# A change to a kernel

A Trainium2 kernel in Tile. Each change is traced through the code before it is run; then its result is given, and at the end why.

## The inputs

From the reference program:

~~~python
kernel_name = 'mk_adj_preln_d2_adj_512_5e125e'
~~~

The reference program's inputs, by name, type and shape:

~~~text
x: float32 [128, 128, 512]
adj: float32 [128, 128, 128]
L0_gnn_W1: float32 [1024, 512]
L0_gnn_b1: float32 [1024]
L0_gnn_gamma: float32 [1024]
L0_gnn_beta: float32 [1024]
L0_gnn_W2: float32 [512, 1024]
L0_gnn_b2: float32 [512]
L1_gnn_W: float32 [512, 1024]
~~~

## The kernel

This version passes the check below.

~~~python
from contextlib import ExitStack
import concourse.bass as bass
import concourse.tile as tile
from concourse import mybir
from concourse._compat import with_exitstack
FP = mybir.dt.float32
FR = mybir.dt.float32r
AF = mybir.ActivationFunctionType
ALU = mybir.AluOpType
AX = mybir.AxisListType
PSUM = bass.MemoryType.PSUM
DRAM = bass.MemoryType.DRAM
EPS_LN = 1e-5
EPS_DEG = 1e-6
TINY = 1.1754943508222875e-38
DOWN = 1.0 - 2.0**-13
ONE_UP = 1.0 + 2.0**-12
@with_exitstack
def gnn_kernel(
    ctx: ExitStack,
    tc: tile.TileContext,
    x: bass.AP,
    adj: bass.AP,
    w1t: bass.AP,
    b1: bass.AP,
    gamma: bass.AP,
    beta: bass.AP,
    w2t: bass.AP,
    b2: bass.AP,
    wt: bass.AP,
    out: bass.AP,
):
    nc = tc.nc
    N, C, D = x.shape
    DH = w1t.shape[1]
    P = 128
    B = 32
    Q = P // B
    KD, KH = D // P, DH // P
    assert C == P and D == 512 and DH == 2 * D
    ADD, SUB, MUL, MAX, AND = ALU.add, ALU.subtract, ALU.mult, ALU.max, ALU.bitwise_and
    copy = nc.scalar.activation
    HALVES = slice(0, 512), slice(512, 1024)
    const = ctx.enter_context(tc.tile_pool(name="const", bufs=1))
    left = ctx.enter_context(tc.tile_pool(name="left", bufs=1))
    pool = ctx.enter_context(tc.tile_pool(name="pool", bufs=1))
    dram = ctx.enter_context(tc.tile_pool(name="dram", bufs=3, space=DRAM))
    psum = ctx.enter_context(tc.tile_pool(name="psum", bufs=6, space=PSUM))
    def bank(name):
        return psum.tile([P, 512], FP, tag="w", name=name)
    def small_bank(name):
        return psum.tile([P, 512], FP, tag="n", name=name, bufs=2)
    b1_bc = const.tile([P, DH], FP, name="b1_bc")
    b2_bc = const.tile([P, D], FP, name="b2_bc")
    c0 = const.tile([P, D], FP, name="c0")
    gb = const.tile([P, 2, KH], FP, name="gb")
    eps = const.tile([P, 1], FP, name="eps")
    eps_root = const.tile([P, 1], FP, name="eps_root")
    nc.vector.memset(eps, EPS_LN)
    class Half:
        def __init__(self, name):
            self.name = name
            self.raw = const.tile([P, KD, 512], FP, tag=name + "d", name=name + "r")
            self.h, self.l = (const.tile([P, KD, 512], FP, tag=name + m, name=name + m).bitcast(FR)
                              for m in "hl")
            self.d = None
        def up(self, i, eng=nc.scalar):
            t = self.raw[:, 2 * i : 2 * i + 2]
            if eng is nc.scalar:
                copy(t, t, AF.Copy, scale=4096.0)
            else:
                eng.tensor_scalar(t, t, 4096.0, None, MUL)
        def high(self, i):
            c = slice(2 * i, 2 * i + 2)
            copy(self.h[:, c], self.raw[:, c], AF.Copy, scale=DOWN / 4096.0)
        def low(self, i):
            c = slice(2 * i, 2 * i + 2)
            nc.vector.scalar_tensor_tensor(self.l[:, c], self.h[:, c], -4096.0, self.raw[:, c], MUL, ADD)
        def rest(self, i, eng=nc.vector):
            if self.d is None:
                self.d = const.tile([P, KD, 512], FP, tag=self.name + "d", name=self.name + "d").bitcast(FR)
            c = slice(2 * i, 2 * i + 2)
            eng.tensor_tensor(self.d[:, c], self.l[:, c], self.h[:, c], SUB)
    w1, w2, w3 = ([Half(f"w{n}{i}") for i in range(2)] for n in (1, 2, 3))
    def load_w1(half, i):
        src = w1t.rearrange("(k p) h -> p k h", p=P)
        c = slice(2 * i, 2 * i + 2)
        nc.sync.dma_start(out=w1[half].raw[:, c], in_=src[:, c, HALVES[half]])
    def load_w2(half):
        src = w2t.rearrange("(j k a) o -> j a k o", j=Q, a=B)
        for j in range(Q):
            nc.sync.dma_start(out=w2[half].raw[B * j : B * (j + 1)],
                              in_=src[j, :, KD * half : KD * (half + 1)])
    def load_w3(half):
        src = wt.rearrange("(n j k a) o -> n j a k o", n=2, j=Q, a=B)
        for j in range(Q):
            nc.sync.dma_start(out=w3[half].raw[B * j : B * (j + 1)], in_=src[1 - half, j])
    def scale_w2(k, eng):
        t = w2[k // KD].raw[:, k % KD]
        if eng is nc.scalar:
            copy(t, t, AF.Copy, scale=vector_of(1, k))
        else:
            eng.tensor_scalar(t, t, vector_of(1, k), None, MUL)
    def load_bias(dst, src):
        nc.sync.dma_start(out=dst, in_=src.partition_broadcast(P))
    def load_affine():
        for j in range(Q):
            for i, v in enumerate((beta, gamma)):
                nc.gpsimd.dma_start(
                    out=gb[B * j : B * (j + 1), i].rearrange("a (l m) -> a l m", m=2),
                    in_=v.rearrange("(l a) (j m) -> j a l m", a=B, j=Q)[j])
        nc.gpsimd.tensor_scalar(gb[:, 1], gb[:, 1], 4096.0, None, MUL)
    def vector_of(i, k):
        c = 2 * (k % 4) + k // 4
        return gb[:, i, c : c + 1]
    BETA = []
    def beta_row(k):
        if not BETA:
            BETA.append(bank("pc"))
        nc.tensor.matmul(BETA[0], vector_of(0, k).to_broadcast([P, P]), w2[k // KD].raw[:, k % KD],
                         start=(k == 0), stop=(k == KH - 1))
    def beta_out():
        nc.vector.tensor_copy(c0, BETA[0])
    X, ADJ, ADJB, ANT = {}, {}, {}, {}
    def load_blocks(dst, src, queue=nc.sync):
        for j in range(Q):
            queue.dma_start(
                out=dst[B * j : B * (j + 1)].rearrange("b (i a) -> b i a", a=B),
                in_=src.rearrange("(i b) (j a) -> j b i a", b=B, a=B)[j],
            )
    def load_x(g):
        X[g] = pool.tile([P, D], FP, tag="x", name="x_t", bufs=6)
        nc.sync.dma_start(out=X[g], in_=x[g])
    def load_adj(g):
        ADJ[g] = pool.tile([P, P], FP, tag="adj", name="adj_t", bufs=2)
        nc.sync.dma_start(out=ADJ[g], in_=adj[g])
    def load_adjb(g, queue=nc.sync):
        ADJB[g] = pool.tile([P, P], FP, tag="adjb", name="adjb", bufs=2)
        load_blocks(ADJB[g], adj[g], queue)
    NM, SD, RS = {}, {}, {}
    def centre(key, sums, width):
        NM[key] = nm = pool.tile([P, 1], FP, tag=f"nm{key[0]}", name="nm", bufs=2)
        copy(nm, sums, AF.Copy, scale=-1.0 / width)
    def spread(key, src, junk, width):
        ss = pool.tile([P, 1], FP, tag=f"ss{key[0]}", name="ss", bufs=2)
        copy(junk, src, AF.Square, bias=NM[key], accum_out=ss)
        SD[key] = sd = pool.tile([P, 1], FP, tag=f"sd{key[0]}", name="sd", bufs=2)
        copy(sd, ss, AF.Sqrt, bias=eps, scale=1.0 / width)
    def sums(key, src, junk, width, func=AF.Identity):
        sm = pool.tile([P, 1], FP, tag=f"sm{key[0]}", name="sm", bufs=2)
        copy(junk, src, func, accum_out=sm)
        centre(key, sm, width)
    def scales(g, kind):
        key = kind, g
        RS[key] = rs = pool.tile([P, 2], FP, tag=f"rs{kind}", name="rs", bufs=2)
        nc.vector.reciprocal(rs[:, 0:1], SD.pop(key))
        nc.vector.tensor_tensor(rs[:, 1:2], NM.pop(key), rs[:, 0:1], MUL)
    def normalise(key, dst, src, func):
        rs = RS.pop(key)
        copy(dst, src, func, bias=rs[:, 1:2], scale=rs[:, 0:1])
    SB, HT, S, DN, H0, Z, PZ = ({} for _ in range(7))
    def mean_operator(g):
        a = ADJ.pop(g)
        deg = pool.tile([P, 1], FP, tag="deg", name="deg", bufs=2)
        nc.vector.tensor_reduce(deg, a, AX.X, ADD)
        nc.vector.tensor_scalar(deg, deg, EPS_DEG, None, MAX)
        nc.vector.reciprocal(deg, deg)
        nc.vector.tensor_scalar(a, a, deg, None, MUL)
        ADJ[g] = a
    def mean_out(g):
        ANT[g] = trip_out(ADJ.pop(g), "an")
    def mean_in(g):
        d = ANT[g]
        ANT[g] = pool.tile([P, P], FP, tag="anb", name="anb")
        load_blocks(ANT[g], d)
    def mean_transpose(g):
        anb = ANT[g]
        ANT[g] = pool.tile([P, P], FP, tag="ant", name="ant", bufs=2)
        nc.vector.transpose(ANT[g], anb)
    def incidence(g):
        HT[g] = at = pool.tile([P, P], FP, tag="ht", name="adjt")
        nc.vector.transpose(at, ADJB.pop(g))
        SB[g] = sb = pool.tile([P, P + 1], FP, tag="sb", name="sb")
        nc.vector.tensor_copy(sb[:, P : P + 1], at[:, 0:1])
        nc.vector.tensor_scalar(at, at, 0.0, None, ALU.not_equal)
        cnt = pool.tile([P, 1], FP, tag="cnt", name="cnt", bufs=2)
        nc.vector.tensor_reduce(cnt, at, AX.X, ADD)
        nc.vector.tensor_scalar(cnt, cnt, 1.0, None, MAX)
        nc.vector.reciprocal(cnt, cnt)
        nc.vector.tensor_scalar(sb[:, :P], at, cnt, None, MUL)
    def node_matrix(g):
        ps = small_bank("ps_s")
        nc.tensor.matmul(ps[:, : P + 1], HT.pop(g), SB.pop(g), start=True, stop=True)
        S[g] = pool.tile([P, P], FP, tag="s", name="s", bufs=4)
        copy(S[g], ps[:, :P], AF.Copy)
        inv = pool.tile([P, 1], FP, tag="inv", name="inv", bufs=2)
        w = ps[:, P : P + 1]
        nc.vector.tensor_scalar(inv, w, TINY, None, MAX)
        nc.vector.reciprocal(inv, inv)
        DN[g] = dn = pool.tile([P, 2], FP, tag="dinv", name="dinv", bufs=6)
        nc.vector.scalar_tensor_tensor(dn[:, 0:1], w, 0.0, inv, ALU.is_gt, MUL)
        nc.vector.tensor_scalar(dn[:, 1:2], dn[:, 0:1], ONE_UP, None, MUL)
    def x_sums(g, tag="B"):
        H0[g] = pool.tile([P, D], FP, tag=tag, name="h0")
        sums((1, g), X[g], H0[g], D)
        spread((1, g), X[g], H0[g], D)
    def x_norm(g):
        normalise((1, g), H0[g], X[g], AF.Relu)
    def residual(g, eng=nc.gpsimd):
        eng.tensor_tensor(X[g], X[g], H0[g], ADD)
        eng.tensor_tensor(X[g], X[g], b2_bc, ADD)
    def conv1_nodes(g):
        PZ[g] = z = small_bank("pz")
        for k in range(KD):
            nc.tensor.matmul(z[:, k * P : (k + 1) * P], H0[g][:, k * P : (k + 1) * P], S[g],
                             start=True, stop=True)
    def conv1_high(g, early=False):
        if early:
            z = [left.tile([P, KD, P], FP, tag=f"h{i}", name="z") for i in (1, 2, 3)]
        else:
            z = left.tile([P, 3, KD, P], FP, tag="z", name="z")
            z = [z[:, i] for i in range(3)]
        z = [v.bitcast(FR) for v in z]
        h, l, d = (v.rearrange("p k c -> p (k c)") for v in z)
        pz = PZ.pop(g)
        copy(h, pz, AF.Copy, scale=DOWN)
        Z[g] = [lambda k, v=v: v[:, k, :] for v in z]
        def low():
            nc.vector.tensor_tensor(l, pz, h, SUB)
        def rest():
            nc.vector.scalar_tensor_tensor(d, h, 2.0**-12, l, MUL, SUB)
        PZ[g] = low, rest
    def conv1_low(g):
        PZ[g][0]()
    def conv1_rest(g):
        PZ.pop(g)[1]()
    def product(left, halves, main, name, between=None):
        kk = KD * len(halves)
        def right(m, k):
            return getattr(halves[k // KD], "hld"[m])[:, k % KD, :]
        pm, pd = bank(name + "m"), bank(name + "d")
        for i in range(2):
            for k in range(kk):
                nc.tensor.matmul(pm, left[i](k), right(i, k), start=(i == 0 and k == 0),
                                 stop=(i == 1 and k == kk - 1))
        main(pm)
        if between:
            between()
        for k in range(kk):
            nc.tensor.matmul(pd, left[2](k), right(2, k), start=(k == 0),
                             stop=(k == kk - 1), skip_group_check=True)
        return pd
    R, PR, NT, N_LEFT, G, PG, PY, H3, H3T, H_LEFT, GB, PB, OP = ({} for _ in range(13))
    def conv1_weights(g, half):
        PR[g, half] = product(Z[g], w1[half : half + 1], lambda pm: PY.update({(g, half): pm}), "r")
    def conv1_main(g, half):
        if half == 0:
            R[g] = pool.tile([P, DH], FP, tag="r", name="r")
        copy(R[g][:, HALVES[half]], PY.pop((g, half)), AF.Copy, scale=DN[g][:, 1:2])
    def conv1_out(g, half, eng=nc.gpsimd):
        cols = HALVES[half]
        r, dn = R[g][:, cols], DN[g]
        nc.vector.scalar_tensor_tensor(r, PR.pop((g, half)), dn[:, 0:1], r, MUL, ADD)
        eng.tensor_tensor(r, r, b1_bc[:, cols], ADD)
    def inner_sums(g):
        sums((2, g), R[g], R[g], DH, AF.Relu)
        spread((2, g), R[g], pool.tile([P, DH], mybir.dt.bfloat16, tag="hbt", name="junk"), DH)
    def inner_norm(g):
        normalise((2, g), R[g], R[g], AF.Identity)
    def trip_out(src, name):
        d = dram.tile(list(src.shape), FP, tag=name + "d", name=name + "_scratch")
        nc.sync.dma_start(out=d, in_=src)
        return d
    def trip_in(d, tag, name):
        width = d.shape[1]
        t = (left if tag == "t2" else pool).tile([P, Q, width // P, B], FP, tag=tag, name=name + "b")
        for j in range(Q):
            nc.sync.dma_start(out=t[B * j : B * (j + 1)].rearrange("b i k a -> b i (k a)"),
                              in_=d.rearrange("(i b) (j e) -> j b i e", b=B, j=Q)[j])
        return t
    def turned(t, tag, name):
        nt = left.tile([P, t.shape[2], P], FP, tag=tag, name=name + "t")
        nc.vector.transpose(nt.rearrange("p k (i b) -> p k i b", b=B),
                            t.rearrange("p i k a -> p k i a"))
        return nt
    def inner_out(g):
        NT[g] = trip_out(R.pop(g), "n")
    def inner_in(g):
        NT[g] = trip_in(NT[g], "t2", "n")
    SPLIT = {}
    def split_high(key, a, tags):
        h, l, d = ([list(a.shape), FP, tag, key[0] + m] for tag, m in zip(tags, "hld"))
        def part(shape, dtype, tag, name):
            return left.tile(shape, dtype, tag=tag, name=name).bitcast(FR)
        h = part(*h)
        copy(h, a, AF.Copy, scale=DOWN)
        def low(eng=nc.gpsimd):
            SPLIT[key] = part(*l)
            eng.tensor_tensor(SPLIT[key], a, h, SUB)
        def rest():
            low = SPLIT.pop(key)
            t = part(*d)
            nc.vector.scalar_tensor_tensor(t, h, 2.0**-12, low, MUL, SUB)
            return [lambda k, v=v: v[:, k, :] for v in (h, low, t)]
        return low, rest
    def inner_turn(g):
        NT[g] = turned(NT[g], "t1", "n")
    def inner_high(g):
        NT[g] = split_high(("n", g), NT[g], ("t3", "t2", "t1"))
    def inner_low(g, *eng):
        NT[g][0](*eng)
    def inner_rest(g):
        N_LEFT[g] = NT.pop(g)[1]()
    def conv2_weights(g, between):
        PG[g] = product(N_LEFT.pop(g), w2, lambda pm: PY.update({g: pm}), "g", between)
    def conv2_main(g):
        G[g] = t = pool.tile([P, D], FP, tag="A", name="g")
        copy(t, PY.pop(g), AF.Copy, scale=ONE_UP)
    def conv2_weights_out(g):
        nc.vector.tensor_tensor(G[g], PG.pop(g), G[g], ADD)
    def conv2_bias(g, eng=nc.gpsimd):
        eng.tensor_tensor(G[g], G[g], c0, ADD)
    def conv2_nodes(g):
        PY[g] = py = small_bank("py")
        nc.tensor.matmul(py, S.pop(g), G.pop(g), start=True, stop=True)
    def conv2_out(g):
        nc.vector.scalar_tensor_tensor(X[g], PY.pop(g), DN.pop(g)[:, 0:1], X[g], MUL, ADD)
    def layer1_sums(g):
        H3[g] = pool.tile([P, D], FP, tag="A", name="h3")
        sums((3, g), X[g], H3[g], D)
        spread((3, g), X[g], H3[g], D)
    def layer1_norm(g):
        normalise((3, g), H3[g], X[g], AF.Relu)
    def layer1_trip_out(g):
        H3T[g] = trip_out(H3.pop(g), "h")
    def layer1_trip_in(g):
        H3T[g] = trip_in(H3T[g], "hbt", "h")
    def layer1_turn(g):
        H3T[g] = turned(H3T[g], "h1", "h")
    def layer1_high(g):
        H3T[g] = split_high(("h", g), H3T[g], ("h2", "h3", "h1"))
    def layer1_low(g, *eng):
        H3T[g][0](*eng)
    def layer1_rest(g):
        H_LEFT[g] = H3T.pop(g)[1]()
    def layer1_mean(g):
        GB[g] = t = pool.tile([P, D], FP, tag="B", name="gb_t")
        PB[g] = product(H_LEFT[g], w3[:1],
                        lambda pm: copy(t, pm, AF.Copy, scale=ONE_UP), "b")
    def layer1_mean_out(g):
        nc.vector.tensor_tensor(GB[g], PB.pop(g), GB[g], ADD)
    def layer1_self(g):
        OP[g] = product(H_LEFT.pop(g), w3[1:], lambda pm: PB.update({g: pm}), "a")
    def layer1_self_main(g):
        o = pool.tile([P, D], FP, tag="A", name="o")
        copy(o, PB.pop(g), AF.Copy, scale=ONE_UP)
        OP[g] = o, OP[g]
    def aggregate(g):
        nc.tensor.matmul(OP[g][1], ANT.pop(g), GB.pop(g), start=False, stop=True,
                         skip_group_check=True)
    def finish(g):
        o, pd = OP.pop(g)
        nc.vector.tensor_tensor(o, pd, o, ADD)
        nc.vector.scalar_tensor_tensor(X[g], o, 0.0, X[g], MAX, ADD)
        nc.sync.dma_start(out=out[g], in_=X.pop(g))
    def step(s, extra={}, done=()):
        def do(f, g, *a):
            if 0 <= g < N and f not in done:
                f(g, *a)
            for x in extra.get(f.__name__ + "".join(map(str, a)), ()):
                x()
        def between():
            do(aggregate, s - 3)
        do(layer1_low, s - 3)
        do(conv2_bias, s - 2)
        do(conv1_weights, s, 0)
        do(conv1_main, s, 0)
        do(conv1_out, s, 0)
        do(layer1_rest, s - 3)
        do(residual, s + 1)
        do(mean_operator, s - 2)
        do(mean_out, s - 2)
        do(conv1_weights, s, 1)
        do(conv1_main, s, 1)
        do(conv1_out, s, 1)
        do(conv2_nodes, s - 2)
        do(conv2_out, s - 2)
        do(inner_turn, s - 1)
        do(conv1_nodes, s + 1)
        do(layer1_sums, s - 2)
        do(inner_high, s - 1)
        do(inner_low, s - 1)
        do(scales, s - 2, 3)
        do(mean_in, s - 2)
        do(conv1_high, s + 1)
        do(layer1_mean, s - 3)
        do(layer1_norm, s - 2)
        do(layer1_trip_out, s - 2)
        do(conv1_low, s + 1)
        do(conv1_rest, s + 1)
        do(layer1_mean_out, s - 3)
        do(layer1_self, s - 3)
        do(inner_sums, s)
        do(inner_rest, s - 1)
        do(layer1_trip_in, s - 2)
        do(layer1_self_main, s - 3)
        do(scales, s, 2)
        do(incidence, s + 2)
        do(inner_norm, s)
        do(inner_out, s)
        if 0 <= s - 1 < N:
            conv2_weights(s - 1, between)
        else:
            between()
        do(finish, s - 3)
        do(load_adjb, s + 4)
        do(load_adj, s - 1)
        do(inner_in, s)
        do(load_x, s + 3)
        do(x_sums, s + 2)
        do(layer1_turn, s - 2)
        do(scales, s + 2, 1)
        do(conv2_main, s - 1)
        do(x_norm, s + 2)
        do(conv2_weights_out, s - 1)
        do(layer1_high, s - 2)
        do(mean_transpose, s - 2)
        do(node_matrix, s + 2)
    def head():
        copy(eps_root, eps, AF.Sqrt)
        load_x(0)
        load_adjb(0, nc.scalar)
        for half in range(2):
            for i in range(2):
                load_w1(half, i)
        load_affine()
        load_x(1)
        load_adjb(1)
        load_bias(b1_bc, b1)
        for half in range(2):
            load_w2(half)
        load_bias(b2_bc, b2)
        load_x(2)
        load_adjb(2)
        load_adj(0)
        x_sums(0)
        w1[0].up(0)
        w1[0].high(0)
        scales(0, 1)
        x_norm(0)
        w1[0].up(1)
        w1[0].high(1)
        incidence(0)
        w1[0].low(0)
        node_matrix(0)
        conv1_nodes(0)
        w1[0].low(1)
        w1[1].up(0)
        w1[1].high(0)
        w1[0].rest(0)
        conv1_high(0)
        conv1_low(0)
        conv1_rest(0)
        w1[0].rest(1)
        w1[1].up(1)
        w1[1].high(1)
        w1[1].low(0)
        x_sums(1, "A")
        scales(1, 1)
        w1[1].low(1)
        incidence(1)
        x_norm(1)
        conv1_weights(0, 0)
        conv1_main(0, 0)
        for k in range(2):
            beta_row(k)
            scale_w2(k, nc.scalar)
        w1[1].rest(0)
        w1[1].rest(1)
        node_matrix(1)
        conv1_nodes(1)
        conv1_weights(0, 1)
        conv1_high(1, True)
        conv1_low(1)
        conv1_rest(1)
        conv1_main(0, 1)
        for k in range(2, 4):
            beta_row(k)
        conv1_weights(1, 0)
        conv1_out(0, 0, nc.vector)
        for k in range(2, 4):
            scale_w2(k, nc.vector)
        for i in range(2):
            w2[0].high(i)
        conv1_out(0, 1, nc.vector)
        load_adjb(3)
        load_w3(0)
        load_w3(1)
        for k in range(4, 8):
            beta_row(k)
        conv1_weights(1, 1)
        inner_sums(0)
        w2[0].low(0)
        w2[0].low(1)
        residual(0)
        for k in range(4, 6):
            scale_w2(k, nc.vector)
        scales(0, 2)
        inner_norm(0)
        inner_out(0)
        for k in range(6, 8):
            scale_w2(k, nc.vector)
        incidence(2)
        x_sums(2)
        scales(2, 1)
        w2[1].high(0)
        w2[1].low(0)
        x_norm(2)
        node_matrix(2)
        conv1_nodes(2)
        w2[1].high(1)
        w2[1].low(1)
        conv1_high(2)
        conv1_low(2)
        conv1_rest(2)
        conv1_main(1, 0)
        conv1_main(1, 1)
        beta_out()
        inner_in(0)
        load_x(3)
        load_adjb(4)
        load_x(4)
        load_adjb(5)
        inner_turn(0)
        inner_high(0)
        w3[0].up(0)
        w3[0].high(0)
        conv1_out(1, 0, nc.vector)
        inner_low(0, nc.vector)
        conv1_out(1, 1, nc.vector)
        conv1_weights(2, 0)
        conv1_weights(2, 1)
        for i in range(2):
            w2[0].rest(i)
        residual(1)
        inner_sums(1)
        w2[1].rest(0)
        scales(1, 2)
        inner_norm(1)
        inner_out(1)
        w3[0].up(1)
        w3[0].high(1)
        w2[1].rest(1)
        inner_rest(0)
        conv2_weights(0, lambda: None)
        residual(2)
        incidence(3)
        x_sums(3)
        scales(3, 1)
        x_norm(3)
        node_matrix(3)
        conv1_nodes(3)
        conv2_main(0)
        conv2_weights_out(0)
        conv2_bias(0, nc.vector)
        conv2_nodes(0)
        conv1_high(3, True)
        conv1_main(2, 0)
        conv1_main(2, 1)
        conv1_low(3)
        conv1_rest(3)
        conv1_weights(3, 0)
        conv1_weights(3, 1)
        inner_in(1)
        conv2_out(0)
        conv1_out(2, 0, nc.vector)
        layer1_sums(0)
        inner_turn(1)
        conv1_out(2, 1, nc.vector)
        inner_high(1)
        scales(0, 3)
        inner_low(1, nc.vector)
        layer1_norm(0)
        layer1_trip_out(0)
        w3[0].low(0)
        w3[1].up(0)
        w3[1].high(0)
        inner_rest(1)
        conv2_weights(1, lambda: None)
        inner_sums(2)
        w3[0].low(1)
        scales(2, 2)
        conv2_main(1)
        inner_norm(2)
        conv2_weights_out(1)
        conv2_bias(1, nc.vector)
        conv2_nodes(1)
        conv2_out(1)
        inner_out(2)
        layer1_trip_in(0)
        mean_operator(0)
        mean_out(0)
        load_adj(1)
        w3[1].low(0)
        w3[1].up(1)
        w3[1].high(1)
        w3[1].low(1)
        residual(3)
        incidence(4)
        x_sums(4)
        scales(4, 1)
        layer1_turn(0)
        layer1_high(0)
        layer1_low(0, nc.vector)
        x_norm(4)
        node_matrix(4)
        layer1_rest(0)
        w3[0].rest(0)
        w3[0].rest(1)
        inner_in(2)
        mean_in(0)
        w3[1].rest(0)
        w3[1].rest(1)
        mean_transpose(0)
        load_adjb(6)
        load_x(5)
    with tc.manual_schedule():
        head()
        step(3, done=(conv1_weights, conv2_bias, conv2_nodes, conv2_out,
                      layer1_low, layer1_rest))
        for s in range(4, N + 3):
            step(s)
_OUT = ((128, 128, 512), "float32")
def kernel(x, adj, L0_gnn_W1, L0_gnn_b1, L0_gnn_gamma, L0_gnn_beta, L0_gnn_W2, L0_gnn_b2, L1_gnn_W):
    import numpy as np
    import concourse.bacc as bacc
    from concourse.bass_utils import run_bass_kernel_spmd
    given = {
        "x": np.asarray(x),
        "adj": np.asarray(adj),
        "w1t": np.asarray(L0_gnn_W1).T,
        "b1": np.asarray(L0_gnn_b1),
        "gamma": np.asarray(L0_gnn_gamma).reshape(-1, 128).T,
        "beta": np.asarray(L0_gnn_beta).reshape(-1, 128).T,
        "w2t": np.asarray(L0_gnn_W2).T,
        "b2": np.asarray(L0_gnn_b2),
        "wt": np.asarray(L1_gnn_W).T,
    }
    nc = bacc.Bacc("TRN2", target_bir_lowering=False, num_devices=1)
    arrays, args = {}, []
    for name, a in given.items():
        a = np.ascontiguousarray(a)
        arrays[f"in_{name}_dram"] = a
        args.append(nc.dram_tensor(f"in_{name}_dram", a.shape, mybir.dt.from_np(a.dtype), kind="ExternalInput").ap())
    shape, dtype = _OUT
    args.append(nc.dram_tensor("out_dram", shape, mybir.dt.from_np(np.dtype(dtype)), kind="ExternalOutput").ap())
    with tile.TileContext(nc) as tc:
        gnn_kernel(tc, *args)
    r = run_bass_kernel_spmd(nc, [arrays], core_ids=[0])
    return r.results[0]["out_dram"]
~~~

## The check

Each version is built for the chip and then run in the instruction-level simulator with its race detector on. The run must end, and the outputs must be finite and agree with the reference within bounds. A version can fail by a data race, a semaphore race, a deadlock, NaN or inf, wrong values, a read of memory that it has not written, or a refusal by the build. The simulator fills memory that was never written with NaN and refuses most reads of bytes that still belong to an earlier tile. Tile gives a tile its slot at its first write; tiles of one tag take their slots in the order in which the code first writes them, while other ready work may be reordered; a deadlock over slots is found when the kernel is built.

## Change 1, to the kernel above

~~~diff
--- before.py
+++ after.py
@@ -163,7 +163,7 @@
         a = ADJ.pop(g)
         deg = pool.tile([P, 1], FP, tag="deg", name="deg", bufs=2)
         nc.vector.tensor_reduce(deg, a, AX.X, ADD)
-        nc.vector.tensor_scalar(deg, deg, EPS_DEG, None, MAX)
+        nc.vector.tensor_scalar(deg, deg, EPS_DEG, 1.0 / 4096.0, MAX, MUL)
         nc.vector.reciprocal(deg, deg)
         nc.vector.tensor_scalar(a, a, deg, None, MUL)
         ADJ[g] = a
@@ -175,8 +175,13 @@
         load_blocks(ANT[g], d)
     def mean_transpose(g):
         anb = ANT[g]
-        ANT[g] = pool.tile([P, P], FP, tag="ant", name="ant", bufs=2)
-        nc.vector.transpose(ANT[g], anb)
+        full = pool.tile([P, P], FP, tag="ant", name="ant")
+        nc.vector.transpose(full, anb)
+        parts = pool.tile([P, 3, P], FP, tag="anp", name="anp").bitcast(FR)
+        ANT[g] = h, l, d = [parts[:, i] for i in range(3)]
+        copy(h, full, AF.Copy, scale=DOWN / 4096.0)
+        nc.vector.scalar_tensor_tensor(l, h, -4096.0, full, MUL, ADD)
+        nc.vector.scalar_tensor_tensor(d, h, -4097.0, full, MUL, ADD)
     def incidence(g):
         HT[g] = at = pool.tile([P, P], FP, tag="ht", name="adjt")
         nc.vector.transpose(at, ADJB.pop(g))
@@ -191,7 +196,7 @@
     def node_matrix(g):
         ps = small_bank("ps_s")
         nc.tensor.matmul(ps[:, : P + 1], HT.pop(g), SB.pop(g), start=True, stop=True)
-        S[g] = pool.tile([P, P], FP, tag="s", name="s", bufs=4)
+        S[g] = pool.tile([P, P], FP, tag="s", name="s", bufs=3)
         copy(S[g], ps[:, :P], AF.Copy)
         inv = pool.tile([P, 1], FP, tag="inv", name="inv", bufs=2)
         w = ps[:, P : P + 1]
@@ -234,7 +239,7 @@
         PZ[g][0]()
     def conv1_rest(g):
         PZ.pop(g)[1]()
-    def product(left, halves, main, name, between=None):
+    def product(left, halves, main, name):
         kk = KD * len(halves)
         def right(m, k):
             return getattr(halves[k // KD], "hld"[m])[:, k % KD, :]
@@ -244,8 +249,6 @@
                 nc.tensor.matmul(pm, left[i](k), right(i, k), start=(i == 0 and k == 0),
                                  stop=(i == 1 and k == kk - 1))
         main(pm)
-        if between:
-            between()
         for k in range(kk):
             nc.tensor.matmul(pd, left[2](k), right(2, k), start=(k == 0),
                              stop=(k == kk - 1), skip_group_check=True)
@@ -301,7 +304,7 @@
             low = SPLIT.pop(key)
             t = part(*d)
             nc.vector.scalar_tensor_tensor(t, h, 2.0**-12, low, MUL, SUB)
-            return [lambda k, v=v: v[:, k, :] for v in (h, low, t)]
+            return [lambda k, v=v: v[:, k] for v in (h, low, t)] if len(a.shape) > 2 else (h, low, t)
         return low, rest
     def inner_turn(g):
         NT[g] = turned(NT[g], "t1", "n")
@@ -311,8 +314,8 @@
         NT[g][0](*eng)
     def inner_rest(g):
         N_LEFT[g] = NT.pop(g)[1]()
-    def conv2_weights(g, between):
-        PG[g] = product(N_LEFT.pop(g), w2, lambda pm: PY.update({g: pm}), "g", between)
+    def conv2_weights(g):
+        PG[g] = product(N_LEFT.pop(g), w2, lambda pm: PY.update({g: pm}), "g")
     def conv2_main(g):
         G[g] = t = pool.tile([P, D], FP, tag="A", name="g")
         copy(t, PY.pop(g), AF.Copy, scale=ONE_UP)
@@ -339,8 +342,8 @@
         H3T[g] = turned(H3T[g], "h1", "h")
     def layer1_high(g):
         H3T[g] = split_high(("h", g), H3T[g], ("h2", "h3", "h1"))
-    def layer1_low(g, *eng):
-        H3T[g][0](*eng)
+    def layer1_low(g):
+        H3T[g][0](nc.vector)
     def layer1_rest(g):
         H_LEFT[g] = H3T.pop(g)[1]()
     def layer1_mean(g):
@@ -349,15 +352,22 @@
                         lambda pm: copy(t, pm, AF.Copy, scale=ONE_UP), "b")
     def layer1_mean_out(g):
         nc.vector.tensor_tensor(GB[g], PB.pop(g), GB[g], ADD)
+    def layer1_mean_high(g):
+        GB[g] = split_high(("b", g), GB[g], ("h2", "h3", "h1"))
+    def layer1_mean_low(g):
+        GB[g][0]()
+    def layer1_mean_rest(g):
+        GB[g] = GB[g][1]()
     def layer1_self(g):
         OP[g] = product(H_LEFT.pop(g), w3[1:], lambda pm: PB.update({g: pm}), "a")
     def layer1_self_main(g):
-        o = pool.tile([P, D], FP, tag="A", name="o")
+        o = pool.tile([P, D], FP, tag="hbt", name="o")
         copy(o, PB.pop(g), AF.Copy, scale=ONE_UP)
         OP[g] = o, OP[g]
     def aggregate(g):
-        nc.tensor.matmul(OP[g][1], ANT.pop(g), GB.pop(g), start=False, stop=True,
-                         skip_group_check=True)
+        for i, (left, right) in enumerate(zip(ANT.pop(g), GB.pop(g))):
+            nc.tensor.matmul(OP[g] if i == 2 else PB[g], left, right, start=False, stop=i > 0,
+                             skip_group_check=True)
     def finish(g):
         o, pd = OP.pop(g)
         nc.vector.tensor_tensor(o, pd, o, ADD)
@@ -369,24 +379,29 @@
                 f(g, *a)
             for x in extra.get(f.__name__ + "".join(map(str, a)), ()):
                 x()
-        def between():
-            do(aggregate, s - 3)
+        do(layer1_turn, s - 3)
+        do(layer1_self_main, s - 4)
+        do(layer1_high, s - 3)
+        do(conv2_bias, s - 2)
         do(layer1_low, s - 3)
-        do(conv2_bias, s - 2)
+        do(finish, s - 4)
+        do(layer1_rest, s - 3)
+        do(load_x, s + 2)
         do(conv1_weights, s, 0)
         do(conv1_main, s, 0)
         do(conv1_out, s, 0)
-        do(layer1_rest, s - 3)
         do(residual, s + 1)
+        do(mean_transpose, s - 3)
         do(mean_operator, s - 2)
         do(mean_out, s - 2)
         do(conv1_weights, s, 1)
         do(conv1_main, s, 1)
         do(conv1_out, s, 1)
+        do(node_matrix, s + 1)
         do(conv2_nodes, s - 2)
         do(conv2_out, s - 2)
+        do(conv1_nodes, s + 1)
         do(inner_turn, s - 1)
-        do(conv1_nodes, s + 1)
         do(layer1_sums, s - 2)
         do(inner_high, s - 1)
         do(inner_low, s - 1)
@@ -397,35 +412,29 @@
         do(layer1_norm, s - 2)
         do(layer1_trip_out, s - 2)
         do(conv1_low, s + 1)
+        do(layer1_mean_out, s - 3)
+        do(layer1_mean_high, s - 3)
+        do(layer1_mean_low, s - 3)
         do(conv1_rest, s + 1)
-        do(layer1_mean_out, s - 3)
         do(layer1_self, s - 3)
         do(inner_sums, s)
         do(inner_rest, s - 1)
         do(layer1_trip_in, s - 2)
-        do(layer1_self_main, s - 3)
         do(scales, s, 2)
         do(incidence, s + 2)
+        do(layer1_mean_rest, s - 3)
         do(inner_norm, s)
         do(inner_out, s)
-        if 0 <= s - 1 < N:
-            conv2_weights(s - 1, between)
-        else:
-            between()
-        do(finish, s - 3)
+        do(conv2_weights, s - 1)
+        do(aggregate, s - 3)
         do(load_adjb, s + 4)
         do(load_adj, s - 1)
         do(inner_in, s)
-        do(load_x, s + 3)
         do(x_sums, s + 2)
-        do(layer1_turn, s - 2)
         do(scales, s + 2, 1)
         do(conv2_main, s - 1)
         do(x_norm, s + 2)
         do(conv2_weights_out, s - 1)
-        do(layer1_high, s - 2)
-        do(mean_transpose, s - 2)
-        do(node_matrix, s + 2)
     def head():
         copy(eps_root, eps, AF.Sqrt)
         load_x(0)
@@ -552,7 +561,7 @@
         w3[0].high(1)
         w2[1].rest(1)
         inner_rest(0)
-        conv2_weights(0, lambda: None)
+        conv2_weights(0)
         residual(2)
         incidence(3)
         x_sums(3)
@@ -586,7 +595,7 @@
         w3[1].up(0)
         w3[1].high(0)
         inner_rest(1)
-        conv2_weights(1, lambda: None)
+        conv2_weights(1)
         inner_sums(2)
         w3[0].low(1)
         scales(2, 2)
@@ -611,9 +620,8 @@
         scales(4, 1)
         layer1_turn(0)
         layer1_high(0)
-        layer1_low(0, nc.vector)
+        layer1_low(0)
         x_norm(4)
-        node_matrix(4)
         layer1_rest(0)
         w3[0].rest(0)
         w3[0].rest(1)
@@ -621,14 +629,12 @@
         mean_in(0)
         w3[1].rest(0)
         w3[1].rest(1)
-        mean_transpose(0)
         load_adjb(6)
-        load_x(5)
     with tc.manual_schedule():
         head()
         step(3, done=(conv1_weights, conv2_bias, conv2_nodes, conv2_out,
-                      layer1_low, layer1_rest))
-        for s in range(4, N + 3):
+                      layer1_turn, layer1_high, layer1_low, layer1_rest))
+        for s in range(4, N + 4):
             step(s)
 _OUT = ((128, 128, 512), "float32")
 def kernel(x, adj, L0_gnn_W1, L0_gnn_b1, L0_gnn_gamma, L0_gnn_beta, L0_gnn_W2, L0_gnn_b2, L1_gnn_W):
~~~

### Trace

**1. The diff, hunk by hunk.**
- `mean_operator`: a second scalar op, `1.0 / 4096.0` with MUL, on `deg`.
- `mean_transpose`: `full` in tag `ant` (now one slot), new tag `anp` `[P,3,P]`, three float32r parts.
- `node_matrix`: tag `s` goes from `bufs=4` to `bufs=3`.
- `product`, `conv2_weights`: `between` removed.
- `split_high.rest`: for a 2-D input it returns plain tiles.
- `layer1_low`: always on `nc.vector`.
- New `layer1_mean_high/low/rest`: tags `h2`, `h3`, `h1`. `o` moves from tag `A` to `hbt`.
- `aggregate`: three matmuls, two into `PB[g]`, one into `OP[g]`.
- `step`: `node_matrix(s+1)` moves ahead of `conv2_nodes(s-2)`; turn, high, self_main and finish move to the next step; `load_x(s+2)` goes early.
- `head`: drops `node_matrix(4)`, `mean_transpose(0)` and `load_x(5)`. The loop runs to `N + 4`.

**2. Arithmetic of the scaled mean.** `deg` becomes max(deg, 1e-6)/4096, so `a` is 4096·an and `full` is 4096·anᵀ. Then h ≈ an, l = 4096·lo and d = 4096·lo − h, the form of `Half.h/l/d`. GB's split gives h, a−h and h·2⁻¹² − l. With cross terms, pm·(1+2⁻¹²) + pd equals the full product. `aggregate` adds parts 0 and 1 to `PB[g]` (the pm of `layer1_self`) and part 2 to `OP[g]` (its pd). `copy(o, PB.pop(g), AF.Copy, scale=ONE_UP)` comes one step later, so the factor is applied after all additions. The matmuls have `start=False`, so as the Trainium skill's PSUM page states they add where earlier matmuls of the group set the bits, and every column was written by that group. This closes.

**3. Is every moved value there before it is read?** `aggregate(s-3)` follows `layer1_self(s-3)` and `layer1_mean_rest(s-3)`. `mean_transpose(s-3)` reads `anb`, filled by `mean_in(s-2)` one step earlier, or by `mean_in(0)` in head. In `step(3)`, turn, high, low and rest are in `done` because head ran them, while `mean_transpose(0)` is not in `done` and runs there. `node_matrix(4)` runs in `step(3)` after head's `incidence(4)`. The last finish is g=127 at s=131=N+3, inside `range(4, N + 4)`. Closes.

**4. Tags `x` and `hbt`.** At `load_x(s+2)`, live X are s-3 to s+1, five tiles, plus the new one: six slots. At s=3 these are 0..4 plus 5. `hbt`: `layer1_turn(s-3)` reads the trip tile, then `o` is written, `finish(s-4)` reads it, then come junk and the next trip tile. Each reader precedes the next writer. Closes.

**5. Tags `h2`/`h3` inverted.** `layer1_mean_high` writes a new `h2` tile before the code reaches `layer1_self(s-3)`, which still reads the old `h2` through `H_LEFT`. Is that a cycle? The ScalarE copy waits for TensorE's `layer1_self`. TensorE's earlier work there is `layer1_mean` and `conv1_nodes`, and neither waits for that copy. Its banks in tag `w` come free from `conv1_main` and `conv1_out`, both earlier. TensorE can therefore go ahead and the copy follows, if the scheduler lets TensorE pass a blocked ScalarE instruction. No cycle by dependence.

**6. Space.** Const is 155,712 bytes plus the eps tiles; left is 18,432; the large pool tags are about 29,700. With small tiles padded this is about 205,500 bytes, against roughly 212,992 (208 KiB). Growth is 1536 − 512 − 512 bytes. Fits. PSUM remains 6 + 2 banks.

**7. Tag `s` with three slots, steady state.** At `node_matrix(s+1)` the live tiles are S[s-2], S[s-1] and S[s]. The new S[s+1] needs S[s-2] released, whose last reader is `conv2_nodes(s-2)`, the next call. Order in tag `n` (two banks): ps_s(s+1), py(s-2), pz(s+1). The matmul into ps_s takes one bank, py takes the other, and G[s-2] is ready from `conv2_bias` earlier. `conv2_nodes` runs, S[s-2] is released, the copy fills S[s+1], ps_s is released, then pz(s+1) comes. No cycle here, because `conv1_nodes(s+1)` was moved after `conv2_nodes(s-2)`.

**8. Tag `s` in head.** Does head have the same favourable order? Its relevant lines, unchanged by the diff, are:
`node_matrix(3)`, `conv1_nodes(3)`, `conv2_main(0)`, `conv2_weights_out(0)`, `conv2_bias(0, nc.vector)`, `conv2_nodes(0)`.
Allocations of tag `s` so far are S[0], S[1], S[2], all three slots. S[0] is popped only by `conv2_nodes(0)` (`S.pop(g)`), S[1] by `conv2_nodes(1)` and S[2] by `conv2_nodes(2)`, later still. None is free at `copy(S[3], ps[:, :P], AF.Copy)`. With `bufs=4` the fourth slot served this write.

**9. Following the wait in code order.**
- The ScalarE copy into S[3] waits for the release of S[0], hence for `conv2_nodes(0)` on TensorE.
- `conv1_nodes(3)` on TensorE reads `S[3]` as its moving operand and stands before `conv2_nodes(0)`.
- `conv2_nodes(0)` reads G[0], written first by `conv2_main(0)` on ScalarE, which stands behind the blocked copy.

With each engine in code order under `tc.manual_schedule()`, both TensorE and ScalarE are stuck on themselves.

**10. Could reordering rescue it?** Suppose `conv2_main(0)`, `conv2_weights_out(0)` and `conv2_bias(0)` are taken as ready work ahead of the copy. `conv2_nodes(0)` then needs its output `py = small_bank("py")` in tag `n`. First writes within a tag keep code order: ps_s(3), pz(3), py(0). pz(3) is first written by `conv1_nodes(3)`, which needs S[3]. So S[3] → release of S[0] → `conv2_nodes(0)` → py(0) after pz(3) → `conv1_nodes(3)` → S[3]. The cycle closes even with free reordering of ready work.

**11. Earlier points in head.** S[0], S[1] and S[2] take their slots without waiting. The operand forms are legal: `tensor_scalar` with two immediates on SBUF, and the GpSimd subtract of `layer1_mean_low` on SBUF only. `mean_transpose` uses SBUF operands, all from partition 0. The removed `conv2_weights` argument is removed in both head calls. Nothing here stops tracing before the slot problem.

**12. Weighing.** The arithmetic, space and step order hold. The inverted `h2`/`h3` use is survivable by dependence. The cut of tag `s` to three slots was matched to the new `step` order but not to head, where the fourth S tile is demanded before the first is consumed. That cycle holds on every permitted schedule and should be found when the kernel is built. The forecast is a deadlock over slots.

Verdict before the run: it deadlocks (chance of passing: 4 in 100).

### Result

The version deadlocked.

~~~text
DeadlockException: Deadlock detected!
Tile s_550 (needed by I-551, InstActivation from kernel.py::200) is waiting for a slot of tag 's' (without tag= or offset=, a tile's tag is its name) of pool 'pool' (bufs=3); all of that tag's slots are held by s_173, s_249, s_388.
If the tiles on a line above must be live at the same time, raise bufs= for their tag or give some of them another tag.
  line 663, in kernel: with tile.TileContext(nc) as tc:
~~~

## Trying a fix

Steps 8 to 10 found it: s_550 is S[3], and s_173, s_249 and s_388 are S[0], S[1] and S[2] in the three slots. A fourth slot must return: it serves head and `step`, whose `node_matrix` also precedes the oldest tile's last reader, without reordering head.

~~~diff
--- before.py
+++ after.py
@@ -197,5 +197,5 @@
         ps = small_bank("ps_s")
         nc.tensor.matmul(ps[:, : P + 1], HT.pop(g), SB.pop(g), start=True, stop=True)
-        S[g] = pool.tile([P, P], FP, tag="s", name="s", bufs=3)
+        S[g] = pool.tile([P, P], FP, tag="s", name="s", bufs=4)
         copy(S[g], ps[:, :P], AF.Copy)
         inv = pool.tile([P, 1], FP, tag="inv", name="inv", bufs=2)
~~~

Four slots hold S[0] to S[3] in head and S[s-2] to S[s+1] in `step`, so no write there waits for a later reader. The cost is 512 bytes. Tag by tag, `left` takes 24,576 rather than step 6's 18,432; with small tiles at 32 bytes the total is about 211,900 of about 212,800. Space is tight, and the inverted `h2`/`h3` order or the sums that `aggregate` reopens in `PB[g]` could still fail. Passing is likelier than not. Chance of passing: 77 in 100.

The patched version passed the check.

The run confirms that a fourth slot of tag `s` ends the deadlock, and that the formerly hidden parts, the `h2`/`h3` order and the sums in `PB[g]` among them, pass together; the patched version was not run on a chip. The patch cures the fault and adds no order. It gives up the saving of one `s` slot, 512 bytes. No part was tested alone, and no second place needs mending.

## Why change 1 failed

The deciding rule comes from the check's text: a tile takes its slot at its first write, and tiles of one tag are first written in code order. In head a fourth tile of tag `s` is written before the last reader of the first, and the code order of tag `n` closes the cycle. The kernel before the change had the same order in head, protected by `bufs=4`.

On a chip. The build stops while the instructions are being ordered, so no program exists and nothing reaches a chip.

The trace in hindsight. The forecast was right. Steps 8 to 10 decided it.

Step 6 is false in "left is 18,432". Tags `t1`, `t2`, `t3` take 4096 bytes each, `h1`, `h2`, `h3` 2048 each, and `z` 6144, which makes 24,576. "About 205,500 bytes" should then be about 211,400, if small tiles pad to 32 bytes. That is still below about 212,800, and the patched version, with 512 bytes more, fits as well.

Step 7 is false in "was moved after `conv2_nodes(s-2)`". In `step` before the change `conv1_nodes(s+1)` already followed `conv2_nodes(s-2)`, and the diff moves it only past `inner_turn(s-1)`. What moved is `node_matrix`, from `s + 2` at the end of the step to `s + 1` just before `conv2_nodes(s-2)`. The order that step 7 lists is the printed one, so its conclusion for the steady state does not depend on this. No run tested that conclusion with three slots.

Step 5 rested on a condition, "if the scheduler lets TensorE pass a blocked ScalarE instruction". The patched version keeps that order of `h2` and `h3`, builds and passes. Its pass also settles, within the check, the doubts about the mean arithmetic, tag `hbt` and the moved step order.

To carry over. When a change lowers `bufs=` for a tag after reordering a steady-state loop, count the live tiles of that tag in the hand-written prologue too, and see whether the last reader of the oldest tile comes before the first write of the extra one. If it comes after, the build deadlocks only where that reader cannot run until the extra tile is written, so follow what the reader itself waits for, slots of other tags included.
